# Filler matmuls on the tensor engine during start-up, into PSUM banks not yet in use

A Trainium2 kernel in raw Bass, reviewed for correctness before it was run.

## The reference

~~~python
import numpy as np
import jax
import jax.numpy as jnp
def _softmax(x, axis=-1):
    return jax.nn.softmax(x, axis=axis)
def _gelu(x):
    return jax.nn.gelu(x, approximate=True)
def _silu(x):
    return jax.nn.silu(x)
def _sigmoid(x):
    return jax.nn.sigmoid(x)
def _layernorm(x, axis=-1, eps=1e-05):
    m = jnp.mean(x, axis=axis, keepdims=True)
    v = jnp.var(x, axis=axis, keepdims=True)
    return (x - m) / jnp.sqrt(v + eps)
def _scatter_add(tgt, idx, src, axis=0):
    return tgt.at[idx].add(src)
def _segment_sum(src, seg, n):
    return jax.ops.segment_sum(src, seg, n)
kernel_name = 'mk_flamingo_gated_d1_seqx_r4_0d0f90'
def setup_inputs(seed: int=0):
    np.random.seed(seed)
    _w = jnp.asarray
    def _rec_inputs():
        import jax
        import jax.numpy as jnp
        _rk = jax.random.key(seed)
        x = -0.0002928 + 1 * jax.random.normal(jax.random.fold_in(_rk, 1), (32, 256, 256), jnp.float32)
        _lenS = 256 - jax.random.randint(jax.random.fold_in(_rk, 7), (32,), 0, max(1, 256 // 4) + 1, jnp.int32)
        _lenS2 = 256 - jax.random.randint(jax.random.fold_in(_rk, 8), (32,), 0, max(1, 256 // 4) + 1, jnp.int32)
        _ctx_1024P = jax.random.normal(jax.random.fold_in(_rk, 11), (32, 16, 256), jnp.float32)
        _ctx_1024c = jax.random.dirichlet(jax.random.fold_in(_rk, 511), 0.3 * jnp.ones((16,), jnp.float32), (32, 256))
        _ctx_1024t = jnp.einsum('bsk,bkd->bsd', _ctx_1024c, _ctx_1024P)
        _ctx_1024t = _ctx_1024t * jax.lax.rsqrt(jnp.mean(jnp.square(_ctx_1024t)) + 1e-12) * 0.953939
        ctx_1024 = -1.39393e-06 + 0.999914 * (_ctx_1024t + 0.3 * jax.random.normal(jax.random.fold_in(_rk, 611), (32, 256, 256), jnp.float32))
        _g = jax.random.normal(jax.random.fold_in(_rk, 9001), (2, 1), jnp.float32)
        _g = jnp.sign(_g) * jnp.maximum(jnp.abs(_g), 1.0) + (_g == 0) * 1.0
        g_xattn = _g[0]
        g_ffn = _g[1]
        return (x, ctx_1024, g_xattn, g_ffn)
    x, ctx_1024, g_xattn, g_ffn = _rec_inputs()
    def _L0_xattn_setup():
        import jax, jax.numpy as jnp
        import numpy as np
        B, S, D, NH = (2, 512, 256, 8)
        DH = D // NH
        EPS = 1e-06
        LN_EPS = 1e-05
        def _mlstm_cell(q, k, v, igate_w, igate_b, fgate_w, fgate_b, ln_scale):
            Slen = q.shape[0]
            ifg = jnp.concatenate([q, k, v], axis=-1)
            ig = (ifg @ igate_w.T + igate_b).T
            fg = (ifg @ fgate_w.T + fgate_b).T
            qh = q.reshape(Slen, NH, DH).transpose(1, 0, 2)
            kh = k.reshape(Slen, NH, DH).transpose(1, 0, 2)
            vh = v.reshape(Slen, NH, DH).transpose(1, 0, 2)
            log_f = jax.nn.log_sigmoid(fg)
            cs = jnp.cumsum(log_f, axis=1)
            fg_mat = cs[:, :, None] - cs[:, None, :]
            mask = jnp.tril(jnp.ones((Slen, Slen), dtype=bool))
            log_fg_mat = jnp.where(mask, fg_mat, -jnp.inf)
            log_D = log_fg_mat + ig[:, None, :]
            max_log_D = jnp.max(log_D, axis=-1, keepdims=True)
            D_mat = jnp.exp(log_D - max_log_D)
            qk = jnp.einsum('hsd,htd->hst', qh, kh) / np.sqrt(DH)
            C = qk * D_mat
            normalizer = jnp.maximum(jnp.abs(C.sum(axis=-1, keepdims=True)), jnp.exp(-max_log_D))
            h = jnp.einsum('hst,htd->hsd', C / (normalizer + EPS), vh)
            h = h.transpose(1, 0, 2).reshape(Slen, D)
            mu = h.mean(axis=-1, keepdims=True)
            var = h.var(axis=-1, keepdims=True)
            return (h - mu) / jnp.sqrt(var + LN_EPS) * ln_scale
        key = jax.random.key(seed)
        ks = jax.random.split(key, 8)
        rnd = lambda k, sh, s=1.0: jax.random.normal(k, sh, dtype=jnp.float32) * s
        return {'q': rnd(ks[0], (B, S, D)), 'k': rnd(ks[1], (B, S, D)), 'v': rnd(ks[2], (B, S, D)), 'igate_w': rnd(ks[3], (NH, 3 * D), 0.02), 'igate_b': jnp.linspace(3.0, 6.0, NH, dtype=jnp.float32), 'fgate_w': rnd(ks[4], (NH, 3 * D), 0.02), 'fgate_b': rnd(ks[5], (NH,), 0.3162278), 'ln_scale': jnp.ones((D,), dtype=jnp.float32)}
    _L0_xattn_all = _L0_xattn_setup()
    _L0_xattn_in = {k: v for k, v in _L0_xattn_all.items() if k in ('igate_w', 'igate_b', 'fgate_w', 'fgate_b', 'ln_scale')}
    del _L0_xattn_all
    def _L0_ffn_setup():
        import jax, jax.numpy as jnp
        import numpy as np
        import math
        BETA = 0.9
        THRESHOLD = 1.0
        NUM_STEPS = 5
        ALPHA = 2.0
        @jax.custom_vjp
        def spike_fn(u):
            return (u > 0).astype(u.dtype)
        def _spike_fwd(u):
            return (spike_fn(u), u)
        def _spike_bwd(u, g):
            s = jnp.pi / 2.0 * ALPHA * u
            return (g * (ALPHA / 2.0) / (1.0 + s * s),)
        spike_fn.defvjp(_spike_fwd, _spike_bwd)
        key = jax.random.key(seed)
        k1, k2, k3 = jax.random.split(key, 3)
        n_embd = 256
        x = jax.random.normal(k1, (4, 512, n_embd), dtype=jnp.float32)
        W_fc = jax.random.normal(k2, (4 * n_embd, n_embd), dtype=jnp.float32) / math.sqrt(n_embd)
        W_proj = jax.random.normal(k3, (n_embd, 4 * n_embd), dtype=jnp.float32) / math.sqrt(4 * n_embd)
        return {'x': x, 'W_fc': W_fc, 'W_proj': W_proj}
    _L0_ffn_all = _L0_ffn_setup()
    _L0_ffn_in = {k: v for k, v in _L0_ffn_all.items() if k in ('W_fc', 'W_proj')}
    del _L0_ffn_all
    return {'x': x, 'ctx_1024': ctx_1024, 'g_xattn': g_xattn, 'g_ffn': g_ffn, 'L0_xattn_igate_w': _L0_xattn_in['igate_w'], 'L0_xattn_igate_b': _L0_xattn_in['igate_b'], 'L0_xattn_fgate_w': _L0_xattn_in['fgate_w'], 'L0_xattn_fgate_b': _L0_xattn_in['fgate_b'], 'L0_xattn_ln_scale': _L0_xattn_in['ln_scale'], 'L0_ffn_W_fc': _L0_ffn_in['W_fc'], 'L0_ffn_W_proj': _L0_ffn_in['W_proj']}
def reference(x, ctx_1024, g_xattn, g_ffn, L0_xattn_igate_w, L0_xattn_igate_b, L0_xattn_fgate_w, L0_xattn_fgate_b, L0_xattn_ln_scale, L0_ffn_W_fc, L0_ffn_W_proj):
    import jax
    import jax.numpy as jnp
    def _L0_xattn_ref(q, k, v, igate_w, igate_b, fgate_w, fgate_b, ln_scale):
        import jax, jax.numpy as jnp
        import numpy as np
        B, S, D, NH = (2, 512, 256, 8)
        DH = D // NH
        EPS = 1e-06
        LN_EPS = 1e-05
        def _mlstm_cell(q, k, v, igate_w, igate_b, fgate_w, fgate_b, ln_scale):
            Slen = q.shape[0]
            ifg = jnp.concatenate([q, k, v], axis=-1)
            ig = (ifg @ igate_w.T + igate_b).T
            fg = (ifg @ fgate_w.T + fgate_b).T
            qh = q.reshape(Slen, NH, DH).transpose(1, 0, 2)
            kh = k.reshape(Slen, NH, DH).transpose(1, 0, 2)
            vh = v.reshape(Slen, NH, DH).transpose(1, 0, 2)
            log_f = jax.nn.log_sigmoid(fg)
            cs = jnp.cumsum(log_f, axis=1)
            fg_mat = cs[:, :, None] - cs[:, None, :]
            mask = jnp.tril(jnp.ones((Slen, Slen), dtype=bool))
            log_fg_mat = jnp.where(mask, fg_mat, -jnp.inf)
            log_D = log_fg_mat + ig[:, None, :]
            max_log_D = jnp.max(log_D, axis=-1, keepdims=True)
            D_mat = jnp.exp(log_D - max_log_D)
            qk = jnp.einsum('hsd,htd->hst', qh, kh) / np.sqrt(DH)
            C = qk * D_mat
            normalizer = jnp.maximum(jnp.abs(C.sum(axis=-1, keepdims=True)), jnp.exp(-max_log_D))
            h = jnp.einsum('hst,htd->hsd', C / (normalizer + EPS), vh)
            h = h.transpose(1, 0, 2).reshape(Slen, D)
            mu = h.mean(axis=-1, keepdims=True)
            var = h.var(axis=-1, keepdims=True)
            return (h - mu) / jnp.sqrt(var + LN_EPS) * ln_scale
        return jax.vmap(lambda qq, kk, vv: _mlstm_cell(qq, kk, vv, igate_w, igate_b, fgate_w, fgate_b, ln_scale))(q, k, v)
    def _L0_ffn_ref(x, W_fc, W_proj):
        import jax, jax.numpy as jnp
        import numpy as np
        import math
        BETA = 0.9
        THRESHOLD = 1.0
        NUM_STEPS = 5
        ALPHA = 2.0
        @jax.custom_vjp
        def spike_fn(u):
            return (u > 0).astype(u.dtype)
        def _spike_fwd(u):
            return (spike_fn(u), u)
        def _spike_bwd(u, g):
            s = jnp.pi / 2.0 * ALPHA * u
            return (g * (ALPHA / 2.0) / (1.0 + s * s),)
        spike_fn.defvjp(_spike_fwd, _spike_bwd)
        h = jnp.square(jax.nn.relu(jnp.einsum('bsd,fd->bsf', x, W_fc)))
        y = jnp.einsum('bsf,df->bsd', h, W_proj)
        def step(mem, _):
            reset = jax.lax.stop_gradient(spike_fn(mem - THRESHOLD))
            mem_new = BETA * mem + y - reset * THRESHOLD
            spk = spike_fn(mem_new - THRESHOLD)
            return (mem_new, spk)
        mem0 = jnp.zeros_like(y)
        _, spks = jax.lax.scan(step, mem0, None, length=NUM_STEPS)
        return jnp.sum(spks, axis=0) / NUM_STEPS
    x = x + jnp.tanh(g_xattn[0]) * _L0_xattn_ref(_layernorm(x, axis=-1), ctx_1024, ctx_1024, L0_xattn_igate_w, L0_xattn_igate_b, L0_xattn_fgate_w, L0_xattn_fgate_b, L0_xattn_ln_scale)
    x = x + jnp.tanh(g_ffn[0]) * _L0_ffn_ref(_layernorm(x, axis=-1), L0_ffn_W_fc, L0_ffn_W_proj)
    return x
_drawn_inputs = setup_inputs
def setup_inputs(seed=0):
    import zlib
    import numpy as np
    out = dict(_drawn_inputs(seed))
    spreads = {'L0_xattn_ln_scale': (1.0, 0.2)}
    factors = {}
    for name, (base, spread) in spreads.items():
        noise = np.random.default_rng([zlib.crc32(name.encode()), seed]).standard_normal(out[name].shape)
        drawn = base * np.exp(spread * noise) if base else spread * noise
        out[name] = jnp.asarray(drawn.astype(out[name].dtype))
    for name, factor in factors.items():
        out[name] = (out[name] * factor).astype(out[name].dtype)
    return out
~~~

## The kernel before

This version passed the check below.

Parts that the change does not touch are left out, as marked.

~~~python
from contextlib import ExitStack
import numpy as np
import concourse.bass as bass
from concourse import mybir
def lif_thresholds(beta, threshold, steps, top=4.0):
    one, b, th = np.float32(1), np.float32(beta), np.float32(threshold)
    def count(y):
        mem, n = np.float32(0), 0
        for _ in range(steps):
            reset = one if mem - th > 0 else np.float32(0)
            mem = np.float32(np.float32(np.float32(b * mem) + y) - reset * th)
            n += int(mem - th > 0)
        return n
    found = []
    for n in range(1, steps + 1):
        lo, hi = np.float32(0), np.float32(top)
        while True:
            mid = np.float32((float(lo) + float(hi)) / 2)
            if mid == lo or mid == hi:
                break
            lo, hi = (lo, mid) if count(mid) >= n else (mid, hi)
        found.append(float(lo))
    return found
def build_block(nc, x, ctx_rows, ctx_cols, g_both, gate_w, gate_b, ln_scale, w_fc_t, w_proj_t, out):
    fp32, bf16, fp32r = mybir.dt.float32, mybir.dt.bfloat16, mybir.dt.float32r
    ALU, ACT = mybir.AluOpType, mybir.ActivationFunctionType
    P = 128
    B, S, D = x.shape
    NH = gate_b.shape[0] // 4
    DH = D // NH
    F = w_fc_t.shape[1]
    ST = S // P
    DC = D // P
    HPC = P // DH
    FT = F // P
    PAIRS = B // 2
    PT = 2 * S
    BANK = 512
    VW = DH + 1
    EPS, LN_EPS = 1e-6, 1e-5
    MASKED = -1.0e30
    HEAD = 6
    TAIL = P - HEAD
    LOG_QK_SCALE = -0.5 * float(np.log(DH))
    THETA = lif_thresholds(0.9, 1.0, 5)
    STEPS = len(THETA)
    UNITS = [(0, (0, 1, 2, 3)), (1, (0, 1, 2, 3)), (0, (4, 5, 6, 7)), (1, (4, 5, 6, 7))]
    U = len(UNITS)
    UPH = U // 2
    GROUPS = [(0, 1), (1, 1), (2, 2)] + [(b, 4) for b in range(4, B, 4)]
    NG = len(GROUPS)
    LN1 = [(0, 1), (1, 1)] + [(b, 2) for b in range(2, B, 2)]
    FIRST = 2
    NX, NC, NQ, NK, NST, NV, NAM, NUN, NCH, NX1, NX2, NRE, NSQ, NXL = 7, 2, 5, 4, 2, 2, 2, 6, 5, 3, 2, 3, 3, 2
    with ExitStack() as ctx:
        def sb(name, shape, dt):
            return ctx.enter_context(nc.sbuf_tensor(name, shape, dt))
        def ps(name, shape, dt=fp32):
            return ctx.enter_context(nc.psum_tensor(name, shape, dt))
# ... lines 60 to 95 left out
        R = 4 * NH
        LOWEST = -3.0e38
# ... lines 98 to 108 left out
        floor = [sb(f"floor{i}", [P, 2 * ST, R], fp32) for i in range(3)]
        decay = [sb(f"decay{i}", [P, BANK], fp32) for i in range(NUN)]
        c_lo = [sb(f"c_lo{i}", [P, BANK], bf16) for i in range(NCH)]
        kw = sb("kw", [P, D], fp32)
        gw_raw = kw[:, 0:3 * DC * 2 * NH].rearrange("p (c g) -> p c g", g=2 * NH)
# ... lines 114 to 117 left out
        rdenom = sb("rdenom", [P, ST, NH], fp32)
        a_fixed = sb("a_fixed", [P, P], bf16)
        m_fixed = sb("m_fixed", [P, P], bf16)
        stat2 = sb("stat2", [P, ST, 6], fp32)
# ... lines 122 to 137 left out
        out_sb = w_raw[:, DC * PT:2 * DC * PT].rearrange("p (t d) -> p t d", d=D)
        arg_ps = ps("arg_ps", [P, BANK])
        qk_ps = ps("qk_ps", [P, BANK])
        z_ps = ps("z_ps", [P, BANK])
        misc_ps = ps("misc_ps", [P, BANK])
        pv_ps = ps("pv_ps", [P, ST, BANK])
        y_ps = ps("y_ps", [P, DC, PT])
        pv_heads = pv_ps[:, :, 0:NH * VW].rearrange("p t (h c) -> p t h c", c=VW)
        h_ps = pv_ps[:, :, 0:D]
        inter_ps = pv_ps[:, :, NH * VW:NH * VW + HPC * VW]
        SPARE = NH * VW + HPC * VW
        denom = pv_ps[:, :, SPARE:SPARE + NH]
        sems = {}
        def sem(name):
            if name not in sems:
                sems[name] = ctx.enter_context(nc.semaphore(name))
# ... lines 154 to 159 left out
        SLOTS = range(1, B // 4 + 3)
# ... lines 161 to 174 left out
        MISC_ORDER = misc_order()
        IN_PSUM = 2
        EARLY = {("g", b): "z" for b in range(6)} | {("fT", g): "z" for g in range(3)} \
            | {("gT", g): ("y1", "y0")[g % 2] for g in range(3)}
        def early_bank(user):
            return EARLY.get(user, "misc")
        def bank_of(user):
            return {"misc": misc_ps[:, :], "z": z_ps[:, :], "y0": y_ps[:, 0, :], "y1": y_ps[:, 1, :]}[early_bank(user)]
        def early_users_done(eng, bank):
            for (kind, i), b in EARLY.items():
                if b == bank and kind == "gT" and i < IN_PSUM:
# ... lines 186 to 206 left out
        SMALL_LOADS = 2 * 16
# ... lines 208 to 229 left out
        def setup_fixed(e):
            e.memset(a_fixed[:, :], 0.0)
            link(e, "gpsimd", e.memset(m_fixed[:, :], 0.0))
            link(e, "gpsimd", e.affine_select(out=a_fixed[:, :], in_=a_fixed[:, :], compare_op=ALU.not_equal, fill=1.0,
                                              base=HEAD - 1, pattern=[[1, P]], channel_multiplier=-1))
            e.affine_select(out=m_fixed[:, :], in_=m_fixed[:, :], compare_op=ALU.is_ge, fill=MASKED, base=HEAD - 1,
                            pattern=[[1, P]], channel_multiplier=-1)
            link(e, "gpsimd", e.affine_select(out=a_fixed[:, :], in_=a_fixed[:, :], compare_op=ALU.is_ge, fill=1.0,
                                              base=S * (P - 1) + TAIL, pattern=[[-1, P]], channel_multiplier=-S))
            e.memset(m_fixed[0:3, :], 1.0)
            e.memset(a_fixed[0:HEAD, :], -1.0).then_inc(sem("fixed_ready"), 1)
        def setup_rows(e, i):
            e.wait_ge(sem("fixed_ready"), 1)
            for rows, fixed in ((a_rows[i], a_fixed), (m_rows[i], m_fixed)):
                ins = e.tensor_copy(rows[:, :, :].rearrange("p h (k s) -> p (h k) s", k=ST),
                                    fixed[:, :].unsqueeze(1).broadcast_to([P, ST * NH, P]))
            ins.then_inc(sem(f"rows_ready{i}"), 1)
        def setup_own(e):
# ... lines 248 to 455 left out
        STACK_Q = ((0, qT_hi), (2, qT_hi), (1, qT_lo), (3, qT_lo))
        STACK_K = ((0, kT_hi), (1, kT_hi), (2, kT_lo), (3, kT_lo))
        STACK_DMAS = len(STACK_Q) + len(STACK_K)
# ... lines 459 to 503 left out
            if not 0 <= g < NG:
                return
            e.wait_ge(sem("g_free"), group_end(g))
            misc_turn(e, ("gT", g))
            r = group_rows(g)
            for k in range(2):
                for t in range(ST):
                    col = k * S + t * P
                    ins = e.transpose(bank_of(("gT", g))[0:r, col:col + P], gates[g % 2][:, k, t, 0:r], ident[:, :])
            ins.then_inc(sem("gate_T"), 1)
        def gate_softplus(e, g):
            if not 0 <= g < NG:
                return
            e.wait_ge(sem("gate_T"), g + 1)
            if g - 1 >= 0:
                e.wait_ge(sem("am_split"), 4 * g)
            r = group_rows(g)
            ins = e.activation(f_log[0:r, :], bank_of(("gT", g))[0:r, S:2 * S], ACT.Abs, bias=gate_bias[0:r, 1:2])
            ins.then_inc(sem("gate_abs"), 1)
            e.wait_ge(sem("gate_abs"), g + 1)
            link(e, "scalar", e.activation(f_log[0:r, :], f_log[0:r, :], ACT.Exp, scale=-1.0))
            e.activation(f_log[0:r, :], f_log[0:r, :], ACT.Ln, bias=1.0).then_inc(sem("gate_softplus"), 1)
        def gate_pre(e, g):
            if not 0 <= g < NG:
                return
            e.wait_ge(sem("gate_abs"), g + 1)
            if g - 1 >= 0:
                e.wait_ge(sem("am_split"), 4 * g)
            r = group_rows(g)
            pre = bank_of(("gT", g))
            if g < IN_PSUM:
                f = pre[0:r, S:2 * S]
                e.tensor_scalar(f, f, gate_bias[0:r, 1:2], 0.0, ALU.add, ALU.min).then_inc(sem("gate_neg"), 1)
            else:
                e.tensor_scalar(f_neg[0:r, :], pre[0:r, S:2 * S], gate_bias[0:r, 1:2], 0.0, ALU.add, ALU.min)
                e.tensor_scalar(i_pre[0:r, :], pre[0:r, 0:S], gate_bias[0:r, 0:1], None, ALU.add).then_inc(sem("gT_free"), 1)
        def gate_cumsum(e, g):
            if not 0 <= g < NG:
                return
            e.wait_ge(sem("gate_softplus"), g + 1)
            if g < IN_PSUM:
                e.wait_ge(sem("gate_neg"), g + 1)
            else:
                e.wait_ge(sem("gT_free"), g - IN_PSUM + 1)
            if g - 1 >= 0:
                e.wait_ge(sem("am_split"), 4 * g)
                e.wait_ge(sem("floor_T"), g)
            r = group_rows(g)
            f = am_of(g)[0:r, 1, :] if g < IN_PSUM else f_neg[0:r, :]
            link(e, "vector", e.tensor_tensor_scan(cs[0:r, :], f, f_log[0:r, :], 0.0, ALU.add, ALU.subtract))
            a = am_of(g)[0:r, 0, :]
            if g < IN_PSUM:
                ins = e.scalar_tensor_tensor(a, a, gate_bias[0:r, 0:1], cs[0:r, :], ALU.add, ALU.subtract)
            else:
                ins = e.tensor_tensor(a, i_pre[0:r, :], cs[0:r, :], ALU.subtract)
            ins.then_inc(sem("gate_cumsum"), 1)
        def gate_cummax(e, g):
            if not 0 <= g < NG:
                return
            e.wait_ge(sem("gate_cumsum"), g + 1)
            r = group_rows(g)
            a, m = am_of(g)[0:r, 0, :], am_of(g)[0:r, 1, :]
            b = low_col[0:r, :].broadcast_to([r, S]) if g < IN_PSUM else a
            link(e, "vector", e.tensor_tensor_scan(m, a, b, LOWEST, ALU.max, ALU.max))
            link(e, "vector", e.tensor_tensor(row_max[0:r, :], m, cs[0:r, :], ALU.add))
            top = m[:, P - 1:P]
            e.tensor_scalar(cs[0:r, 0:P], a[:, 0:P], -1.0, top, ALU.mult, ALU.add)
            e.tensor_scalar(cs[0:r, P:S], m[:, P:S], top, None, ALU.subtract).then_inc(sem("gate_cummax"), 1)
        def am_split(e, g, n):
            if not 0 <= g < NG:
                return
            if n == 0:
                e.wait_ge(sem("gate_cummax"), g + 1)
                if g - 2 >= 0:
                    for b in range(*GROUPS[g - 2][:1], group_end(g - 2)):
                        e.wait_ge(sem(f"ld_am{b % NAM}"), 16 * AM_DMAS * (b // NAM + 1))
            else:
                if 4 * g + n - 1 >= 0:
                    e.wait_ge(sem("am_split"), 4 * g + n)
            r = group_rows(g)
            rest = am_of(g) if g < IN_PSUM else am_rest
            src = (am_of(g) if n < 2 else rest)[0:r, :, :]
            part = am_part[g % 2]
            hi = part[0:r, n // 2, :, :]
            if n % 2 == 0:
                ins = e.activation(hi, src, ACT.Copy)
            else:
                ins = e.tensor_tensor(rest[0:r, :, :] if n == 1 else part[0:r, 2, :, :], src, hi, ALU.subtract)
            ins.then_inc(sem("am_split"), 1)
        AM_DMAS = 6
        def row_loads(e, b, rows, k, first):
            g = group_of(b)
            e.wait_ge(sem(f"rows_ready{b % NAM}"), 1)
            if U * (b - NAM + 1) - 1 >= 0:
                e.wait_ge(sem("arg"), U * (b - NAM + 1))
            row = (b - GROUPS[g][0]) * NH
            for j, split in enumerate((1, 3, 4)):
                e.wait_ge(sem("am_split"), 4 * g + split)
                e.dma_start(rows[b % NAM][first + j:first + j + 1, :, :], am_part[g % 2][row:row + NH, j, k, :])\
                 .then_inc(sem(f"ld_am{b % NAM}"), 16)
        def load_a_rows(e, b):
            if not 0 <= b < B:
                return
            row_loads(e, b, a_rows, 0, 0)
        def load_m_rows(e, b):
            if not 0 <= b < B:
                return
            row_loads(e, b, m_rows, 1, 3)
        def floor_T(e, g):
            if not 0 <= g < NG:
                return
            e.wait_ge(sem("gate_cummax"), g + 1)
            misc_turn(e, ("fT", g))
            r = group_rows(g)
            for k, rows in enumerate((row_max, cs)):
                for t in range(ST):
                    col = (k * ST + t) * R
                    ins = e.transpose(bank_of(("fT", g))[:, col:col + r], rows[0:r, t * P:(t + 1) * P], ident[0:r, 0:r])
            ins.then_inc(sem("floor_T"), 1)
        def floor_exp(e, g):
            if not 0 <= g < NG:
                return
            e.wait_ge(sem("floor_T"), g + 1)
            if g - 3 >= 0:
                e.wait_ge(sem("h_norm"), group_end(g - 3))
            r = group_rows(g)
            src = bank_of(("fT", g))[:, 0:2 * ST * R].rearrange("p (t r) -> p t r", t=2 * ST)
            e.activation(floor[g % 3][:, :, 0:r], src[:, :, 0:r], ACT.Exp, scale=-1.0).then_inc(sem("fT_free"), 1)
        def unit_spans(kt, heads):
            return [(h, slice(i * P, (i + 1) * P)) for i, h in enumerate(heads)]
        def arg(e, b, u):
            if not 0 <= b < B:
                return
            kt, heads = UNITS[u]
            tok = slice(kt * P, (kt + 1) * P)
            e.wait_ge(sem(f"ld_am{b % NAM}"), 16 * AM_DMAS * (b // NAM + 1))
            if b * U + u - 1 >= 0:
                e.wait_ge(sem("decay"), b * U + u)
            for h, cols in unit_spans(kt, heads):
                e.matmul(arg_ps[:, cols], a_rows[b % NAM][:, h, tok], m_rows[b % NAM][:, h, tok], start=(cols.start == 0), stop=False,
                         skip_group_check=True)
            tail = arg_ps[:, :].rearrange("p (h s) -> p h s", s=P)[:, :, TAIL:P - 1]
            e.matmul(tail, ident_b[:, :], behind[:, :, :], start=False, stop=True, skip_group_check=True).then_inc(sem("arg"), 1)
        def qk(e, b, u):
            if not 0 <= b < B:
                return
            kt, heads = UNITS[u]
            slot, tok = b % NST, slice(kt * P, (kt + 1) * P)
            e.wait_ge(sem(f"ld_stack{slot}"), 16 * STACK_DMAS * (b // NST + 1))
            if b * U + u - 1 >= 0:
                e.wait_ge(sem("cmul"), b * U + u)
            for h, cols in unit_spans(kt, heads):
                c, g = h // HPC, h % HPC
                ins = e.matmul(qk_ps[:, cols], k_stack[slot][:, g, c, tok], q_stack[slot][:, g, c, tok], start=True, stop=True)
            ins.then_inc(sem("qk"), 1)
        def decay_exp(e, b, u):
            if not 0 <= b < B:
                return
            i = b * U + u
            e.wait_ge(sem("arg"), i + 1)
            if i - NUN >= 0:
                e.wait_ge(sem("pv"), (i - NUN) // UPH + 1)
            e.activation(decay[i % NUN][:, :], arg_ps[:, :], ACT.Exp, bias=lqk_col[:, :]).then_inc(sem("decay"), 1)
        def cmul(e, b, u):
            if not 0 <= b < B:
                return
            i = b * U + u
            e.wait_ge(sem("qk"), i + 1)
            e.wait_ge(sem("decay"), i + 1)
            e.tensor_tensor(decay[i % NUN][:, :], qk_ps[:, :], decay[i % NUN][:, :], ALU.mult).then_inc(sem("cmul"), 1)
        def c_lo_step(e, b, u):
            if not 0 <= b < B:
                return
            i = b * U + u
            e.wait_ge(sem("cmul"), i + 1)
            if i - NCH >= 0:
                e.wait_ge(sem("pv"), (i - NCH) // UPH + 1)
            c = decay[i % NUN][:, :]
            e.tensor_tensor(c_lo[i % NCH][:, :], c, top(c), ALU.subtract).then_inc(sem("c_lo"), 1)
        def pv(e, b, half):
            if not 0 <= b < B:
                return
            first = half * UPH
            e.wait_ge(sem("c_lo"), b * U + first + UPH)
            e.wait_ge(sem("v_split"), b + 1)
            if half == 0:
                e.wait_ge(sem("state_own"), b + 1)
            for u in range(first, first + UPH):
                kt, heads = UNITS[u]
                i = b * U + u
                for h, cols in unit_spans(kt, heads):
                    out_cols = pv_ps[:, kt, h * VW:(h + 1) * VW]
                    hi, lo = top(decay[i % NUN][:, cols]), c_lo[i % NCH][:, cols]
                    vh, vl = v_hi[b % NV][:, kt, h, :], v_lo[b % NV][:, kt, h, :]
                    e.matmul(out_cols, hi, vh, start=True, stop=False, skip_group_check=True)
                    e.matmul(pv_ps[:, kt, h * VW:h * VW + DH], hi, vl, start=False, stop=False, skip_group_check=True)
                    ins = e.matmul(out_cols, lo, vh, start=False, stop=True, skip_group_check=True)
            ins.then_inc(sem("pv"), 1)
        def by_head(tile):
            return tile.rearrange("p (c g e) -> p c g e", c=DC, g=HPC)
        def spread(per_head, n):
            return per_head.rearrange("p (c g) -> p c g", c=DC).unsqueeze(3).broadcast_to([P, DC, HPC, n])
        def k_weigh(e, b):
            if not 0 <= b < B:
                return
            g = group_of(b)
            row = (b - GROUPS[g][0]) * NH
            e.wait_ge(sem(f"ld_v{b % NC}"), 16 * (b // NC + 1))
            e.wait_ge(sem("fT_free"), g + 1)
            if b - 1 >= 0:
                e.wait_ge(sem("state"), b)
            e.tensor_tensor(kw[:, :].rearrange("p (c d g) -> p c g d", c=DC, g=HPC),
                            v_in[b % NC][:, 0, :].rearrange("p (c g d) -> p c g d", c=DC, g=HPC),
                            spread(floor[g % 3][:, ST, row:row + NH], DH), ALU.mult).then_inc(sem("k_weigh"), 1)
        def k_weigh_lo(e, b):
            if not 0 <= b < B:
                return
            e.wait_ge(sem("k_weigh"), b + 1)
            e.tensor_tensor(kw_lo[:, :], kw[:, :], top(kw[:, :]), ALU.subtract).then_inc(sem("k_weigh_lo"), 1)
        def state(e, b):
            if not 0 <= b < B:
                return
            e.wait_ge(sem("k_weigh_lo"), b + 1)
            e.wait_ge(sem("v_split"), b + 1)
            if b - 1 >= 0:
                e.wait_ge(sem("x1_done"), b)
            for c in range(DC):
                hi, lo = top(kw[:, c * P:(c + 1) * P]), kw_lo[:, c * P:(c + 1) * P]
                vh = v_hi[b % NV][:, 0, c * HPC:(c + 1) * HPC, :].rearrange("p h e -> p (h e)")
                vl = v_lo[b % NV][:, 0, c * HPC:(c + 1) * HPC, :]
                most = inter_ps[:, c, :].rearrange("p (g e) -> p g e", e=VW)[:, :, 0:DH]
                e.matmul(inter_ps[:, c, :], hi, vh, start=True, stop=False, skip_group_check=True)
                e.matmul(most, hi, vl, start=False, stop=False, skip_group_check=True)
                ins = e.matmul(inter_ps[:, c, :], lo, vh, start=False, stop=True, skip_group_check=True)
            ins.then_inc(sem("state"), 1)
        def state_own(e, b):
            if not 0 <= b < B:
                return
            e.wait_ge(sem("own_ready"), 1)
            e.wait_ge(sem("state"), b + 1)
            mine = own[:, 0:HPC].unsqueeze(1).unsqueeze(3).broadcast_to([P, DC, HPC, VW])
            e.tensor_tensor(by_head(state_f[:, :]), inter_ps.rearrange("p c (g e) -> p c g e", g=HPC), mine,
                            ALU.mult).then_inc(sem("state_own"), 1)
        def state_lo(e, b):
            if not 0 <= b < B:
                return
            e.wait_ge(sem("state_own"), b + 1)
            if b - 1 >= 0:
                e.wait_ge(sem("inter"), b)
            e.tensor_tensor(s_lo[:, :], state_f[:, :], top(state_f[:, :]), ALU.subtract).then_inc(sem("state_lo"), 1)
        def inter(e, b):
            if not 0 <= b < B:
                return
            e.wait_ge(sem("state_lo"), b + 1)
            n = b % NQ
            for c in range(DC):
                cols = slice(c * HPC * VW, (c + 1) * HPC * VW)
                s_top = top(state_f[:, cols])
                for i, (q, part) in enumerate(((qT_hi, s_top), (qT_hi, s_lo[:, cols]), (qT_lo, s_top))):
                    ins = e.matmul(inter_ps[:, c, :], q[n][:, c, P:S], part, start=(i == 0), stop=(i == 2),
                                   skip_group_check=True)
            ins.then_inc(sem("inter"), 1)
        def h_norm(e, b):
# ... lines 767 to 782 left out
            e.tensor_tensor(h_ps.rearrange("p t (h d) -> p t h d", d=DH), pv_heads[:, :, :, 0:DH],
                            rdenom[:, :, :].unsqueeze(3).broadcast_to([P, ST, NH, DH]), ALU.mult).then_inc(sem("h_norm"), 1)
        def ln2_stats(e, b):
            if not 0 <= b < B:
# ... lines 787 to 875 left out
        JOBS = [(0, slice(0, ST)), (0, slice(ST, 2 * ST))] + [(p, slice(0, 2 * ST)) for p in range(1, PAIRS - 1)] \
# ... lines 877 to 879 left out
        LAST = len(JOBS) - 2
        def y_bank(q):
            if q < LAST:
                return job_cols(y_ps, q)
            return (arg_ps, qk_ps)[q - LAST][:, :].rearrange("p (c s) -> p c s", c=DC)
        def y_rows(q):
            if q < LAST:
                return job_rows(y_ps, q)
            return (arg_ps, qk_ps)[q - LAST][:, :].rearrange("p (t d) -> p t d", d=D)
        def tokens(q):
            tiles = JOBS[q][1]
            return slice(tiles.start * P, tiles.stop * P)
        def z_step(e, q, j):
# ... lines 893 to 895 left out
            if q == 0 and j == 0:
                early_users_done(e, "z")
            if j == 0:
                e.wait_ge(sem("wfc_ready"), 2)
# ... lines 900 to 942 left out
        def y_step(e, q, j):
# ... lines 944 to 946 left out
            if j == 0:
# ... lines 948 to 954 left out
                else:
                    early_users_done(e, f"y{q}")
            e.wait_ge(sem("square_lo"), n + 1)
            hi, lo = sq_hi[n % NSQ][:, tokens(q)], sq_lo[n % NSQ][:, tokens(q)]
            y, whole = y_bank(q), JOBS[q][1] == slice(0, 2 * ST)
            for c in range(DC):
                for i, (w, h) in enumerate(((wpr_hi, hi), (wpr_hi, lo), (wpr_lo, hi))):
                    ins = e.matmul(y[:, c, :], w[:, j, c * P:(c + 1) * P], h,
                                   start=(j == 0 and i == 0 and (c == 0 or whole)), stop=(j == FT - 1 and i == 2),
                                   skip_group_check=True)
            ins.then_inc(sem("y"), 1)
        def spikes_step(e, q, n):
# ... lines 967 to 979 left out
        def count_T(e, q):
# ... lines 981 to 984 left out
            for t in range(JOBS[q][1].stop - JOBS[q][1].start):
                for c in range(DC):
                    ins = e.matmul(rows[:, t, c * P:(c + 1) * P], count[:, c, t * P:(t + 1) * P], ident_b[:, :], start=True, stop=True)
            ins.then_inc(sem("count_T"), 1)
        def out_step(e, q):
# ... lines 990 to 1696 left out
                cmul(e, 4 * n + 5, 2)
                ln3_stats(e, 4 * n + 4)
                ln1_stats(e, 4 * n + 10)
                cmul(e, 4 * n + 5, 3)
                x2_lo_step(e, 4 * n + 3)
                ln3_offset(e, 4 * n + 4)
                state_own(e, 4 * n + 5)
                ln1_stats(e, 4 * n + 11)
                spikes_step(e, 2 * n + 1, 0)
                cmul(e, 4 * n + 6, 0)
                spikes_step(e, 2 * n + 1, 1)
                spikes_step(e, 2 * n + 1, 2)
                ln1_offset(e, 2 * n + 6)
                spikes_step(e, 2 * n + 1, 3)
                x2_lo_step(e, 4 * n + 4)
                spikes_step(e, 2 * n + 1, 4)
                cmul(e, 4 * n + 6, 1)
                out_step(e, 2 * n + 1)
                h_norm(e, 4 * n + 5)
                ln2_stats(e, 4 * n + 5)
                q_lo(e, 4 * n + 10)
                cmul(e, 4 * n + 6, 2)
                x1_step(e, 4 * n + 5)
                cmul(e, 4 * n + 6, 3)
                state_own(e, 4 * n + 6)
                ln3_stats(e, 4 * n + 5)
            ln3_offset(e, 25)
            q_lo(e, 31)
            h_norm(e, 26)
            ln2_stats(e, 26)
            gate_pre(e, 9)
            gate_cumsum(e, 9)
            gate_cummax(e, 9)
            x2_lo_step(e, 25)
            x1_step(e, 26)
            cmul(e, 27, 0)
            ln3_stats(e, 26)
            state_own(e, 27)
            ln3_offset(e, 26)
            cmul(e, 27, 1)
            spikes_step(e, 12, 0)
            spikes_step(e, 12, 1)
            cmul(e, 27, 2)
            spikes_step(e, 12, 2)
            spikes_step(e, 12, 3)
            spikes_step(e, 12, 4)
            cmul(e, 27, 3)
            x2_lo_step(e, 26)
            out_step(e, 12)
            cmul(e, 28, 0)
            h_norm(e, 27)
            cmul(e, 28, 1)
            ln2_stats(e, 27)
            cmul(e, 28, 2)
            x1_step(e, 27)
            cmul(e, 28, 3)
            state_own(e, 28)
            ln3_stats(e, 27)
            cmul(e, 29, 0)
            ln3_offset(e, 27)
            h_norm(e, 28)
            ln2_stats(e, 28)
            cmul(e, 29, 1)
            x1_step(e, 28)
            cmul(e, 29, 2)
            ln3_stats(e, 28)
            cmul(e, 29, 3)
            x2_lo_step(e, 27)
            ln3_offset(e, 28)
            state_own(e, 29)
            spikes_step(e, 13, 0)
            cmul(e, 30, 0)
            spikes_step(e, 13, 1)
            cmul(e, 30, 1)
            spikes_step(e, 13, 2)
            spikes_step(e, 13, 3)
            spikes_step(e, 13, 4)
            cmul(e, 30, 2)
            out_step(e, 13)
            h_norm(e, 29)
            ln2_stats(e, 29)
            x2_lo_step(e, 28)
            x1_step(e, 29)
            state_own(e, 30)
            cmul(e, 30, 3)
            ln3_stats(e, 29)
            ln3_offset(e, 29)
            h_norm(e, 30)
            x2_lo_step(e, 29)
            ln2_stats(e, 30)
            x1_step(e, 30)
            cmul(e, 31, 0)
            ln3_stats(e, 30)
            state_own(e, 31)
            ln3_offset(e, 30)
            cmul(e, 31, 1)
            spikes_step(e, 14, 0)
            spikes_step(e, 14, 1)
            spikes_step(e, 14, 2)
            spikes_step(e, 14, 3)
            spikes_step(e, 14, 4)
            cmul(e, 31, 2)
            out_step(e, 14)
            cmul(e, 31, 3)
            x2_lo_step(e, 30)
            h_norm(e, 31)
            ln2_stats(e, 31)
            x1_step(e, 31)
            ln3_stats(e, 31)
            ln3_offset(e, 31)
            spikes_step(e, 15, 0)
            x2_lo_step(e, 31)
            spikes_step(e, 15, 1)
            spikes_step(e, 15, 2)
            spikes_step(e, 15, 3)
            spikes_step(e, 15, 4)
            out_step(e, 15)
            spikes_step(e, 16, 0)
            spikes_step(e, 16, 1)
            spikes_step(e, 16, 2)
            spikes_step(e, 16, 3)
            spikes_step(e, 16, 4)
            spikes_step(e, 17, 0)
            spikes_step(e, 17, 1)
            spikes_step(e, 17, 2)
            spikes_step(e, 17, 3)
            spikes_step(e, 17, 4)
            out_step(e, 16)
            out_step(e, 17)
        def tensor_program(e):
            q_T(e, 0)
            gate_products(e, 0)
            q_T(e, 1)
            gate_T(e, 0)
            q_T(e, 2)
            gate_products(e, 1)
            floor_T(e, 0)
            gate_T(e, 1)
            state(e, 0)
            qk(e, 0, 0)
            arg(e, 0, 0)
            q_T(e, 3)
            arg(e, 0, 1)
            floor_T(e, 1)
            qk(e, 0, 1)
            arg(e, 0, 2)
            gate_products(e, 2)
            q_T(e, 4)
            gate_products(e, 3)
            arg(e, 0, 3)
            qk(e, 0, 2)
            gate_T(e, 2)
            pv(e, 0, 0)
            inter(e, 0)
            qk(e, 0, 3)
            pv(e, 0, 1)
            qk(e, 1, 0)
            arg(e, 1, 0)
            q_T(e, 5)
            arg(e, 1, 1)
            qk(e, 1, 1)
            arg(e, 1, 2)
            gate_products(e, 4)
            qk(e, 1, 2)
            floor_T(e, 2)
            arg(e, 1, 3)
            state(e, 1)
            qk(e, 1, 3)
            arg(e, 2, 0)
            qk(e, 2, 0)
            gate_products(e, 5)
            x2_T(e, 0)
            pv(e, 1, 0)
            inter(e, 1)
            pv(e, 1, 1)
            qk(e, 2, 1)
            arg(e, 2, 1)
            z_step(e, 0, 0)
            q_T(e, 6)
            arg(e, 2, 2)
            z_step(e, 0, 1)
            qk(e, 2, 2)
            z_step(e, 0, 2)
            qk(e, 2, 3)
            arg(e, 2, 3)
            z_step(e, 0, 3)
            arg(e, 3, 0)
            state(e, 2)
            y_step(e, 0, 0)
            q_T(e, 7)
            z_step(e, 0, 4)
            inter(e, 2)
            pv(e, 2, 0)
            pv(e, 2, 1)
            y_step(e, 0, 1)
            x2_T(e, 1)
            z_step(e, 0, 5)
            y_step(e, 0, 2)
            z_step(e, 0, 6)
            qk(e, 3, 0)
            gate_products(e, 6)
            arg(e, 3, 1)
            gate_products(e, 7)
            gate_T(e, 3)
            y_step(e, 0, 3)
            y_step(e, 0, 4)
            qk(e, 3, 1)
            z_step(e, 0, 7)
            arg(e, 3, 2)
            y_step(e, 0, 5)
            state(e, 3)
            z_step(e, 1, 0)
            z_step(e, 1, 1)
            floor_T(e, 3)
            qk(e, 3, 2)
            y_step(e, 0, 6)
            y_step(e, 0, 7)
            z_step(e, 1, 2)
            arg(e, 3, 3)
            qk(e, 3, 3)
            y_step(e, 1, 0)
            inter(e, 3)
            x2_T(e, 2)
            z_step(e, 1, 3)
            pv(e, 3, 0)
            arg(e, 4, 0)
            qk(e, 4, 0)
            pv(e, 3, 1)
            qk(e, 4, 1)
            z_step(e, 1, 4)
            arg(e, 4, 1)
            q_T(e, 8)
            count_T(e, 0)
            z_step(e, 1, 5)
            arg(e, 4, 2)
            qk(e, 4, 2)
            y_step(e, 1, 1)
            arg(e, 4, 3)
            qk(e, 4, 3)
            z_step(e, 1, 6)
            y_step(e, 1, 2)
            state(e, 4)
            qk(e, 5, 0)
            arg(e, 5, 0)
            pv(e, 4, 0)
            pv(e, 4, 1)
            inter(e, 4)
            arg(e, 5, 1)
            q_T(e, 9)
            y_step(e, 1, 3)
            y_step(e, 1, 4)
            arg(e, 5, 2)
            z_step(e, 1, 7)
            y_step(e, 1, 5)
            qk(e, 5, 1)
            arg(e, 5, 3)
            gate_products(e, 8)
            qk(e, 5, 2)
            gate_products(e, 9)
            arg(e, 6, 0)
            y_step(e, 1, 6)
            x2_T(e, 3)
            state(e, 5)
            qk(e, 5, 3)
            arg(e, 6, 1)
            y_step(e, 1, 7)
            z_step(e, 2, 0)
            arg(e, 6, 2)
            qk(e, 6, 0)
            x2_T(e, 4)
            z_step(e, 2, 1)
            pv(e, 5, 0)
            inter(e, 5)
            z_step(e, 2, 2)
            pv(e, 5, 1)
            qk(e, 6, 1)
            arg(e, 6, 3)
            count_T(e, 1)
            z_step(e, 2, 3)
            y_step(e, 2, 0)
            qk(e, 6, 2)
            q_T(e, 10)
            z_step(e, 2, 4)
            y_step(e, 2, 1)
            z_step(e, 2, 5)
            gate_products(e, 10)
            qk(e, 6, 3)
            state(e, 6)
# ... lines 1985 to 2538 left out
def kernel(x, ctx_1024, g_xattn, g_ffn, L0_xattn_igate_w, L0_xattn_igate_b, L0_xattn_fgate_w, L0_xattn_fgate_b,
# ... lines 2540 to 2548 left out
    arrays = {
# ... lines 2550 to 2555 left out
        "gate_b": np.tile(np.stack([L0_xattn_igate_b, L0_xattn_fgate_b], axis=1), (4, 1)),
# ... lines 2557 to 2562 left out
    args = [nc.dram_tensor(n, a.shape, mybir.dt.from_np(a.dtype), kind="ExternalInput").ap() for n, a in arrays.items()]
    out = nc.dram_tensor("out", x.shape, mybir.dt.float32, kind="ExternalOutput").ap()
# ... lines 2565 to 2568 left out
~~~

## The change

The tensor engine's clock is gated by recent activity, and the first batches leave it idle while layer norms, gates and loads run. The change issues groups of throw-away 128x128x512 bf16 products at the waits in the opening of `tensor_program`, so that the array is warm when the real products arrive. The early groups multiply the constant `a_fixed` into `arg_ps` before its first real use. The later groups write bank 0 of `y_ps`, after its early gate users are done and before the feed-forward accumulates there.

~~~diff
--- before.py
+++ after.py
@@ -630,8 +630,18 @@
             src = bank_of(("fT", g))[:, 0:2 * ST * R].rearrange("p (t r) -> p t r", t=2 * ST)
             e.activation(floor[g % 3][:, :, 0:r], src[:, :, 0:r], ACT.Exp, scale=-1.0).then_inc(sem("fT_free"), 1)
         def unit_spans(kt, heads):
             return [(h, slice(i * P, (i + 1) * P)) for i, h in enumerate(heads)]
+        def idle_products(e, n):
+            e.wait_ge(sem("fixed_ready"), 1)
+            moving = a_fixed[:, :].unsqueeze(1).broadcast_to([P, BANK // P, P])
+            for _ in range(n):
+                e.matmul(arg_ps[:, :], a_fixed[:, :], moving, start=True, stop=True)
+        def idle_later(e, n):
+            early_users_done(e, "y0")
+            moving = a_fixed[:, :].unsqueeze(1).broadcast_to([P, BANK // P, P])
+            for _ in range(n):
+                e.matmul(y_ps[:, 0, :], a_fixed[:, :], moving, start=True, stop=True)
         def arg(e, b, u):
             if not 0 <= b < B:
                 return
             kt, heads = UNITS[u]
@@ -1823,18 +1833,23 @@
             spikes_step(e, 17, 4)
             out_step(e, 16)
             out_step(e, 17)
         def tensor_program(e):
+            idle_products(e, 12)
             q_T(e, 0)
+            idle_products(e, 14)
             gate_products(e, 0)
             q_T(e, 1)
             gate_T(e, 0)
+            idle_products(e, 12)
             q_T(e, 2)
             gate_products(e, 1)
+            idle_products(e, 5)
             floor_T(e, 0)
             gate_T(e, 1)
             state(e, 0)
             qk(e, 0, 0)
+            idle_products(e, 7)
             arg(e, 0, 0)
             q_T(e, 3)
             arg(e, 0, 1)
             floor_T(e, 1)
@@ -1848,10 +1863,12 @@
             gate_T(e, 2)
             pv(e, 0, 0)
             inter(e, 0)
             qk(e, 0, 3)
+            idle_later(e, 7)
             pv(e, 0, 1)
             qk(e, 1, 0)
+            idle_later(e, 4)
             arg(e, 1, 0)
             q_T(e, 5)
             arg(e, 1, 1)
             qk(e, 1, 1)
~~~

## The check

The check is the build for the chip, then a run in the instruction-level simulator with its race detector on. The run must end, and the outputs must be finite and agree with the reference within bounds. The ways it can end:

A. it passes
B. a data race: two accesses to the same memory (SBUF, PSUM or DRAM) that nothing orders, a PSUM bank conflict among them
C. a semaphore race: a wait that different increments can meet, or an increment or clear that is not ordered with a wait and can change what the wait sees
D. deadlock or hang: instructions wait on each other for ever, whether the build finds the cycle, the simulator stops, or the run times out
E. NaN or inf turns up in an output or on the way
F. wrong values: finite, but they differ from the reference by more than the check allows
G. a read of memory that was never written or still holds another tile's data, or an access out of bounds
H. the build refuses the kernel: no space, an operand or instruction that the hardware rules do not allow, or a check of the builder such as low-precision accumulation
I. the chip stops the program with an error

## The review, before the run

**`arg_ps`, 50 filler products (12+14+12+5+7).**
- The last `idle_products(e, 7)` stands before `arg(e, 0, 0)` in the same queue. No filler can therefore meet `decay_exp`, the reader of `arg_ps`.
- `bank_of` offers early users only misc, z, y0 and y1. The other visible use of `arg_ps` is `y_bank` or `y_rows` for the last jobs.
- The fillers overwrite one another with no semaphore. The Trainium skill's PSUM page says matmuls complete in program order, so these writes land in issue order.

**Written bits in `arg_ps`.**
- Each filler sets the bits over the whole bank.
- `arg` opens with `start=(cols.start == 0)`, which clears the 2 KiB bank. The other three spans then overwrite with `start=False`.
- Unit 1 meets the same state after unit 0 in the version that passed.

**`y_ps[:, 0, :]`, 11 filler products (7+4).**
- `("y1", "y0")[g % 2]` puts gT 0 and gT 2 in y1, and only gT 1 in y0. `idle_later` writes y0 and calls `early_users_done(e, "y0")`, so bank and guard match.
- Group 1 is below `IN_PSUM`. The chain on that bank is Abs, `gate_pre`, the scans, then four `am_split` steps.
- The guard's body is not shown. `y_step(e, 0, 0)` already trusts it for the same bank. Completion of group 1 corresponds to `am_split` reaching 8, and every earlier access to the bank is ordered before that count.
- Both fillers precede `y_step(e, 0, 0)`. Its first matmul has `start` true for c == 0 and clears the bank, including the c == 1 columns.

**Operand `a_fixed`.**
- The gpsimd engine clears all of it, linked steps edit it, and the last memset raises `fixed_ready`. `idle_products` waits for that count.
- The values are 0, 1 and -1. `idle_later` has no wait of its own, but it follows five such waits on the same engine.
- It is a tensor of its own, and no later write to it is visible.
- `fixed_ready` is raised once, so repeated waits on 1 are unambiguous. No semaphore or increment is added, so no existing count moves.

**Deadlock at the start.** The tensor engine now waits for gpsimd before `q_T(e, 0)`. This is harmful only if gpsimd reaches `setup_fixed` after work that needs the tensor engine. `setup_fixed` is constant set-up that `setup_rows` and the first row loads need.

**Deadlock at `idle_later(e, 7)`.**
- The engine now waits for `am_split` 8 before `pv(e, 0, 1)` and `qk(e, 1, 0)`. Previously the need came two steps later: `arg(e, 1, 0)` needs `ld_am1`, whose last load waits for 4*1+4 = 8.
- A cycle therefore needs `am_split(1, n)` to stand, on its own engine, behind something that waits for `pv` 2 or `qk` 5.
- `floor_T(e, 1)` is already passed, so `gate_cummax` for group 1 is complete.
- `cmul(0, 0..3)` and `c_lo_step(0, 0..3)` need only products before the filler. With `NCH` 5 and `NUN` 6, batch 0 has no reuse wait.
- `cmul(1, 0)` needs `arg(1, 0)`, so it must already follow `am_split(1, 3)`.
- `h_norm(0)` and its followers could still close the cycle. Placing them before `am_split(1, 3)` would have held up all of batch 1 in the old version. The early vector and scalar orders are not shown, so this place deserves the least trust.

**Shapes.**
- The stationary operand is 128x128 bf16. The moving operand is [128, 4, 128] with a zero step, 512 elements. The output is [128, 512] fp32, exactly one bank.
- The ranks differ, whereas `arg` and `state` match ranks. Element counts agree, and a builder that insists on equal shapes would refuse it.
- `start=True, stop=True` closes each filler's group. Both banks have no open group at those points.

**Numerics.** No filler result is read.

A 0.81, B 0.04, C 0.01, D 0.05, E 0.01, F 0.01, G 0.01, H 0.05, I 0.01

Forecast: A

## The result

The version passed the check. It also gave the right result on a Trainium2 chip.

## An earlier try

An earlier version of this change failed with a data race:

~~~text
PsumBankConflict: PSUM bank conflict (core 0): DVE READ(pv_ps) and the earlier PE WRITE(pv_ps) both use PSUM bank 4, partitions 0-31, and nothing orders them: the earlier instruction is PE instruction #328 and engine DVE is only synchronized with PE instructions through #308. Two engines may not access one 2048-byte PSUM bank within the same 32-partition quadrant at the same time, reads included and whether or not their bytes overlap (here partitions 0-127 on PE and 0-127 on DVE): the bank is one single-ported RAM per partition and the hardware does not arbitrate. On trn2 the NEFF runs to completion and NRT reports TRAINIUM_NC_ERROR_TYPE_PSUM_COLLISION (NRT_EXEC_COMPLETED_WITH_ERR, code 1004), a colliding read can return corrupted data and a colliding Activation or DVE write is mostly dropped; measured for every pairing of a PE write, an Activation read or write and a DVE read or write in one block, clean across quadrants and across banks. Order the two with a semaphore wait, or put them on different banks. (neuron-cc's scheduler fences such pairs, in a pass concourse does not run; Tile serializes the accesses to each PSUM bank.)
[cut]
~~~

From that version to this one:

~~~diff
--- before.py
+++ after.py
@@ -630,22 +630,23 @@
             src = bank_of(("fT", g))[:, 0:2 * ST * R].rearrange("p (t r) -> p t r", t=2 * ST)
             e.activation(floor[g % 3][:, :, 0:r], src[:, :, 0:r], ACT.Exp, scale=-1.0).then_inc(sem("fT_free"), 1)
         def unit_spans(kt, heads):
             return [(h, slice(i * P, (i + 1) * P)) for i, h in enumerate(heads)]
         def idle_products(e, n):
             e.wait_ge(sem("fixed_ready"), 1)
             moving = a_fixed[:, :].unsqueeze(1).broadcast_to([P, BANK // P, P])
             for _ in range(n):
                 e.matmul(arg_ps[:, :], a_fixed[:, :], moving, start=True, stop=True)
-        def idle_narrow(e, n):
+        def idle_later(e, n):
+            early_users_done(e, "y0")
+            moving = a_fixed[:, :].unsqueeze(1).broadcast_to([P, BANK // P, P])
             for _ in range(n):
-                e.matmul(pv_ps[:, 0, SPARE + NH:BANK], a_fixed[:, :], a_fixed[:, 0:BANK - SPARE - NH], start=True, stop=True,
-                         skip_group_check=True)
+                e.matmul(y_ps[:, 0, :], a_fixed[:, :], moving, start=True, stop=True)
         def arg(e, b, u):
             if not 0 <= b < B:
                 return
             kt, heads = UNITS[u]
             tok = slice(kt * P, (kt + 1) * P)
             e.wait_ge(sem(f"ld_am{b % NAM}"), 16 * AM_DMAS * (b // NAM + 1))
             if b * U + u - 1 >= 0:
                 e.wait_ge(sem("decay"), b * U + u)
             for h, cols in unit_spans(kt, heads):
@@ -1857,22 +1858,22 @@
             gate_products(e, 2)
             q_T(e, 4)
             gate_products(e, 3)
             arg(e, 0, 3)
             qk(e, 0, 2)
             gate_T(e, 2)
             pv(e, 0, 0)
             inter(e, 0)
             qk(e, 0, 3)
-            idle_narrow(e, 26)
+            idle_later(e, 7)
             pv(e, 0, 1)
             qk(e, 1, 0)
-            idle_narrow(e, 16)
+            idle_later(e, 4)
             arg(e, 1, 0)
             q_T(e, 5)
             arg(e, 1, 1)
             qk(e, 1, 1)
             arg(e, 1, 2)
             gate_products(e, 4)
             qk(e, 1, 2)
             floor_T(e, 2)
             arg(e, 1, 3)
~~~

## Which parts matter

Each of these was run through the same check:

- the change without its part at lines 1827 to 1828 (from `q_T(e, 0)`) of the kernel before: passed the check
- the change without its part at lines 1831 to 1833 (from `q_T(e, 2)`) of the kernel before: passed the check

## Why

**What the earlier try decides.** The first version sent its later fillers to `pv_ps[:, 0, SPARE + NH:BANK]`. With `NH` 8, `VW` 33 and `HPC` 4, `SPARE` is 264 + 132 = 396, so those were columns 404 to 511, beyond every view of `pv_ps` printed above. The columns were free but the bank was not. The message names a DVE read and a PE write of `pv_ps` in bank 4, with DVE synchronised only through PE instruction #308 and the write at #328.

One place fits the numbers. `qk(e, 1, 0)` issues four matmuls and the second filler group issued sixteen, so #308 plus 20 is #328. If only matmuls are numbered there, #308 can be the last matmul of `pv(e, 0, 1)` and #328 the last filler before `arg(e, 1, 0)`. The DVE reader would then be work on batch 0 that waits for `pv`, such as `h_norm`. Part of `h_norm` is left out, so the reader's identity remains an inference.

**Why `y_ps[:, 0, :]` holds.** The only early user given y0 is gate group 1, from `("y1", "y0")[g % 2]` over three groups. That group works inside PSUM because 1 is below `IN_PSUM`. Abs, `gate_pre`, the scans and `am_split` all use its bank.

`idle_later` opens with `early_users_done(e, "y0")`, so the fillers start only after those users. Four `am_split` steps in each of groups 0 and 1 bring the count to 8, and the last step still reads the bank. The guard's wait is left out.

After the fillers, the next visible user of the bank is `y_step(e, 0, 0)`, on the same engine. It starts with `start=(j == 0 and i == 0 and (c == 0 or whole))`, so no filler value is added into a sum. Later readers must wait for products issued after the fillers. Sending the fillers to y1 under the guard for y0 would have met group 2's gates, which `gate_T(e, 2)` put there shortly before (not run).

**Why `arg_ps` holds.** All 50 early fillers precede `arg(e, 0, 0)` in the tensor queue. Its reader, `decay_exp`, waits with `e.wait_ge(sem("arg"), i + 1)`, and that increment sits on a matmul issued after all 50 of them. `start=(cols.start == 0)` clears the bank's written bits, so the other spans overwrite. One filler group moved behind `arg(e, 0, 0)`, with no wait on `decay`, would have damaged or raced with live arguments (not run).

**Operand.** `a_fixed` is complete when `fixed_ready` reaches 1, and `idle_products` waits for that. `idle_later` inherits the wait by queue order.

**No deadlock.** The tensor engine now waits for group 1's gates before `pv(e, 0, 1)`. Before the change, it needed the same splits at `arg(e, 1, 0)`, two calls later. The run ended, so nothing needed for those splits stands behind `pv(e, 0, 1)` or `qk(e, 1, 0)`.

**Parts left out.** Removing the parts around `q_T(e, 0)`, or those from `q_T(e, 2)`, also passed. Those fillers are therefore not needed for correctness. No such run removed the 7 fillers before `arg(e, 0, 0)` or either call of `idle_later`. Nothing shown measures speed, so whether the fillers warm the clock is open.

## On a chip

This version also gave the right result on a Trainium2 chip, so values are settled for that run. The purpose stays open: the Trainium skill's page on the tensor engine says the array's clock rises after a few microseconds of sustained work, but no timing is shown, and a simulator pass does not show that these fillers reach that state.

## The review in hindsight

The forecast was right. The deciding step was "`idle_later` writes y0 and calls `early_users_done(e, "y0")`, so bank and guard match". It compares whole banks and whole sets of users, which is the comparison that the earlier try fails: free columns in `pv_ps`, with DVE still reading the same bank.

The deadlock step also reached the right conclusion. It found that `arg(e, 1, 0)` already needed the same splits two calls later, and it narrowed a cycle to work that waits for the second `pv` or for `qk(e, 1, 0)`. The run ended, which closes it.

The threshold of 8 is the review's reading of a body that is left out; the printed `am_split` steps support it. The doubt over operand ranks was settled by the build, which accepted a [128, 4, 128] moving operand against a [128, 512] output.

## What to carry to other kernels

When throw-away products are added to fill idle time, choose their target by PSUM bank and not by free columns: the earlier try used columns beyond every printed view and still collided with a DVE read of the same bank. Look for a bank whose earlier users are all finished under a wait and whose next user is on the same engine and opens with `start=True` over every 32-partition quadrant that the fillers wrote, since the written bits are cleared only in the quadrants that matmul writes. Then check that the added wait asks for nothing that depends on work queued behind it.
